# A change to a kernel

A Trainium2 kernel in raw Bass. Each change is traced through the code before it is run; then its result is given, and at the end why.

## The inputs

From the reference program:

~~~python
kernel_name = 'mk_gnn_resnorm_d1_gnn_r8_0c96a6'
_drawn_inputs = setup_inputs
def setup_inputs(seed: int=0):
    np.random.seed(seed)
    _w = jnp.asarray
    def _rec_inputs():
        import jax
        import jax.numpy as jnp
        _gk = jax.random.key(seed)
        x = -0.0006008 + 1.001 * jax.random.normal(jax.random.fold_in(_gk, 1), (6250, 128), jnp.float32)
        src = jax.random.randint(jax.random.fold_in(_gk, 2), (200000,), 0, 6250, jnp.int32)
        dst = jax.random.randint(jax.random.fold_in(_gk, 3), (200000,), 0, 6250, jnp.int32)
        _o = jnp.argsort(dst, stable=True)
        src = src[_o]
        dst = dst[_o]
        edge_type_65 = jax.random.randint(jax.random.fold_in(_gk, 12), (200000,), 0, 65, jnp.int32)
        return (x, src, dst, edge_type_65)
    x, src, dst, edge_type_65 = _rec_inputs()
    def _L0_gnn_setup():
        import jax, jax.numpy as jnp
        import numpy as np
        EPS = 1e-05
        key = jax.random.key(seed)
        ks = jax.random.split(key, 10)
        N, E, F_IN, F_OUT, R = (2500, 80000, 128, 128, 65)
        x = jax.random.normal(ks[0], (N, F_IN), dtype=jnp.float32)
        edge_index = jax.random.randint(ks[1], (2, E), 0, N, dtype=jnp.int64)
        edge_type = jax.random.randint(ks[2], (E,), 0, R, dtype=jnp.int64)
        s = 1.0 / np.sqrt(F_IN)
        W_rel = jax.random.normal(ks[3], (R, F_IN, F_OUT), dtype=jnp.float32) * s
        W_root = jax.random.normal(ks[4], (F_IN, F_OUT), dtype=jnp.float32) * s
        bias = jax.random.normal(ks[5], (F_OUT,), dtype=jnp.float32) * s
        W_res = jax.random.normal(ks[6], (F_IN, F_OUT), dtype=jnp.float32) * s
        b_res = jax.random.normal(ks[7], (F_OUT,), dtype=jnp.float32) * s
        gamma = jnp.ones((F_OUT,), dtype=jnp.float32)
        beta = jnp.zeros((F_OUT,), dtype=jnp.float32)
        return {'x': x, 'edge_index': edge_index, 'edge_type': edge_type, 'W_rel': W_rel, 'W_root': W_root, 'bias': bias, 'W_res': W_res, 'b_res': b_res, 'gamma': gamma, 'beta': beta}
    _L0_gnn_all = _L0_gnn_setup()
    _L0_gnn_in = {k: v for k, v in _L0_gnn_all.items() if k in ('W_rel', 'W_root', 'bias', 'W_res', 'b_res', 'gamma', 'beta')}
    del _L0_gnn_all
    return {'x': x, 'src': src, 'dst': dst, 'edge_type_65': edge_type_65, 'L0_gnn_W_rel': _L0_gnn_in['W_rel'], 'L0_gnn_W_root': _L0_gnn_in['W_root'], 'L0_gnn_bias': _L0_gnn_in['bias'], 'L0_gnn_W_res': _L0_gnn_in['W_res'], 'L0_gnn_b_res': _L0_gnn_in['b_res'], 'L0_gnn_gamma': _L0_gnn_in['gamma'], 'L0_gnn_beta': _L0_gnn_in['beta']}
def setup_inputs(seed=0):
    import zlib
    import numpy as np
    out = dict(_drawn_inputs(seed))
    spreads = {'L0_gnn_gamma': (1.0, 0.2), 'L0_gnn_beta': (0.0, 0.1)}
    factors = {}
    for name, (base, spread) in spreads.items():
        noise = np.random.default_rng([zlib.crc32(name.encode()), seed]).standard_normal(out[name].shape)
        drawn = base * np.exp(spread * noise) if base else spread * noise
        out[name] = jnp.asarray(drawn.astype(out[name].dtype))
    for name, factor in factors.items():
        out[name] = (out[name] * factor).astype(out[name].dtype)
    return out
~~~

## The kernel

This version passes the check below. Parts that the changes do not touch are left out, as marked.

~~~python
from contextlib import ExitStack
import concourse.bass as bass
from concourse import mybir
import numpy as np
F32 = mybir.dt.float32
F32R = mybir.dt.float32r
BF16 = mybir.dt.bfloat16
F16 = mybir.dt.float16
I32 = mybir.dt.int32
ALU = mybir.AluOpType
ACT = mybir.ActivationFunctionType
AX = mybir.AxisListType
ENG = mybir.EngineType
P = 128
GC = 32
TC = 128
SLOTS = 6
WIN = 138
# ... lines 19 to 29 stand in the diff
DVE_READ = 36
DVE_SEG = 40
DVE_CMP = 76
DVE_SUM = 94
DVE_W = 96
WARM = 20
DROWS = 3
PE_ROWS = 108
DVE_COLS = 114
PE_OFFS = 116
# ... lines 40 to 45 left out
def gnn(nc, x, src, dst, et, w_rel, w_root, bias, w_res, b_res, gamma, beta, out):
    N, F = x.shape
    E = src.shape[0]
    R = w_rel.shape[0]
    assert F == P and w_rel.shape[1] == P and w_rel.shape[2] == P
    NCH = ceil_div(E, P)
    ELAST = E - (NCH - 1) * P
    G = ceil_div(NCH, GC)
    NPAIR = G
    NTL = ceil_div(NCH, TC)
    NR = NCH - (NTL - 1) * TC
    GT = TC // GC
    GLAST = ceil_div(NR, GC)
    assert NTL >= 2 and NPAIR >= 3 and 0 < ELAST < P
    W6 = SLOTS * R
    OW = (SLOTS + 1) * R + 1
    GN = WIN + SLOTS
    PREG = GN * R
    XT = N // P
    NREM = N - XT * P
    assert XT % 4 == 0 and 0 < NREM
    XPIECE = XT // 4
    NROOT = XT // 4 + 1
    AGG = 1024 + (XT + 1) * 3 * F
# ... lines 70 to 83 left out
    NB = NT // BG
    assert NB * BG == NT and NB > 3
    BNC = 250
    assert N % BNC == 0
    EARLY = N // BNC - 1
    LAST_G = NPAIR - 1
    xtab = nc.dram_tensor("xtab", (N, 2 * F), F32, kind="Internal").ap()
    hinit = nc.dram_tensor("hinit", (P, N), F32, kind="Internal").ap()
    def last_of_group(c):
        return c % GC == GC - 1 or c == NCH - 1
# ... lines 94 to 100 stand in the diff
        def pb(name, shape, dt):
            return ctx.enter_context(nc.psum_tensor(name, shape, dt))
        def sem(name):
            return ctx.enter_context(nc.semaphore(name))
        wsb = sb("wsb", [P, R * F], F32)
        agg = sb("agg", [P, AGG], F32)
        H = sb("H", [P, N + WIN], F32)
        xg = [sb(f"xg{s}", [P, 2 * F], F32R) for s in range(RING)]
        onehot = [sb(f"onehot{s}", [P, OW], F32R) for s in range(NOH)]
        srcr = sb("srcr", [P, P], I32)
# ... lines 111 to 120 left out
        srcf = sb("srcf", [P, P], F32)
# ... lines 122 to 126 left out
        vT = [sb(f"vT{s}", [P, TC], F32) for s in range(2)]
        segT = [sb(f"segT{s}", [P, TC], F32) for s in range(2)]
        srcT = [sb(f"srcT{s}", [P, TC], I32) for s in range(2)]
        offrow = [sb(f"offrow{s}", [1, TC], I32) for s in range(2)]
        brow = sb("brow", [1, NTL * GT], I32)
        lastg = sb("lastg", [P, NTL * GT], F32)
        NFL = 2 * NTL + NTL * GT
# ... lines 134 to 138 left out
        wsum = sb("wsum", [P, F], F32)
        wroot = sb("wroot", [P, F], F32)
        wres = sb("wres", [P, F], F32)
# ... lines 142 to 152 left out
        NS = 3
        lst = sb("lst", [P, NS, BG, 6], F32)
        lmv = sb("lmv", [P, NS, BG, 2], F32)
        lrs = sb("lrs", [P, NS, 4, BG], F32)
        (B_BIAS, B_RES, GAM, BET, BSUM, BAD, MV, STD, SCL, SHF) = (0, 1, 2, 3, 4, 5, 6, 8, 9, 10)
        (T_B, T_NEXT, T_B65, T_LAST, T_BG, T_OFF, T_LASTG, T_OFF2, T_RISE) = range(9)
        XST = (XT + 1) * 2 * F
        XS0 = 512
        XN0 = XS0 + XST
        XN1 = XN0 + (XT + 1) * F
        assert XS0 + 3 * XPIECE * 2 * F >= PREG and XN0 >= PREG and XN1 + 512 == AGG >= 2 * PREG
        pieces = agg[:, XS0:XN0].rearrange("p (t f) -> p t f", f=2 * F)
        stage = agg[:, XS0:XN0].bitcast(F32R).rearrange("p (t f) -> p t f", f=2 * F)
# ... lines 166 to 172 stand in the diff
        oo = [agg[:, PREG + (NT + s * BG) * P:PREG + (NT + (s + 1) * BG) * P].rearrange("p (t f) -> p t f", f=F)
              for s in range(2)]
        assert (NT + 2 * BG) * P <= PREG
        gdst = agg[:, 0:GK].bitcast(I32)
        get = agg[:, GK:2 * GK].bitcast(I32)
        gkeys = agg[:, 2 * GK:3 * GK]
        gjunk = agg[:, 3 * GK:4 * GK]
        assert 4 * GK <= PREG
        gint = srcr[:, 0:3]
        gcol = tcol
        gkey = tcol[:, 4:5]
        gcnt = prod[:, 0:NGK + 1]
        grel = segr[:, 0:R]
        gdl = srcf[:, 0:NBLK]
# ... lines 187 to 201 left out
        TURN_PAIR = PE_ROWS // GC
        tally = tb[CNT_PAIR % 2]
        turn = tb[TURN_PAIR % 2]
        assert TC % (4 * GC) == 0 and SB % 8 == 0
        assert DVE_CMP > PE_CMP and DVE_CMP % GC > 10 and DVE_SUM // GC == CNT_PAIR
        assert PE_CMP + 2 * NCMP <= DVE_SUM and DVE_OFFS // GC == TURN_PAIR and PE_ROWS % GC > 10
        def pair_of_count(t):
            return (t - 1) * TC // GC + CNT_PAIR
        def pair_of_turn(t):
            return (t - 1) * TC // GC + TURN_PAIR
        rows_in = sem("rows_in")
        x_in = [sem(f"x_in{s}") for s in range(5)]
        w_in = sem("w_in")
        wroot_in = sem("wroot_in")
        small_in = sem("small_in")
        cleared = sem("cleared")
        consts = sem("consts")
        hi_rdy = sem("hi_rdy")
        lo_rdy = sem("lo_rdy")
        tab_out = sem("tab_out")
        tab_rest = sem("tab_rest")
# ... lines 223 to 230 stand in the diff
        cmp_used = sem("cmp_used")
        count_rdy = sem("count_rdy")
        raw_free = sem("raw_free")
        turn_ps = sem("turn_ps")
        colsT_rdy = sem("colsT_rdy")
        offc_rdy = sem("offc_rdy")
        off_ps = sem("off_ps")
        offs_rdy = sem("offs_rdy")
        oh_rdy = sem("oh_rdy")
        gath = [sem(f"gath{s}") for s in range(RING)]
        agg_ps = sem("agg_ps")
# ... lines 242 to 305 left out
        def registers(ap, engine, hi):
            return nc.values_load_multi_w_load_instructions(
                ap, engines=[engine], min_val=0, max_val=hi, skip_runtime_bounds_check_because=CLAMPED)[1]
        def both_paths(eng, fast, general):
            eng.wait_ge(flag_rdy, 1)
            bad = eng.value_load(flag[0:1, 0:1], min_val=0, max_val=P)
            with eng.If(bad == 0):
                fast()
            with eng.Else():
                general()
        def each_chunk(eng, one_chunk):
            with eng.Fori(0, NCH - 1) as i:
# ... lines 318 to 325 stand in the diff
        @block.sync
        def _(sp):
            def load_rows(t):
                a, n = t * TC * P, TC * P
# ... lines 330 to 338 stand in the diff
                            sp.dma_start(tile[1:TC, 0:P], rows(vec, HALO, n - HALO)).then_inc(rows_in, 16)
                        else:
                            sp.dma_start(tile[:, 0:P], rows(vec, a - HALO, a - HALO + n)).then_inc(rows_in, 16)
                        sp.dma_start(tile[:, P:HW], rows(vec, a + HALO, a + HALO + n)).then_inc(rows_in, 16)
                    return
                m = NR - 1
                b = a + m * P
                sp.dma_start(srcr[0:m, :], rows(src, a, b)).then_inc(rows_in, 16)
                sp.dma_start(srcr[m:m + 1, 0:ELAST], src[b:E].rearrange("(a e) -> a e", a=1)).then_inc(rows_in, 16)
                for tile, vec in ((dsth, dst), (eth, et)):
# ... lines 349 to 355 stand in the diff
                sp.dma_start(xnat[:, lo:hi, :], x[0:XT * P, :].rearrange("(p t) f -> p t f", t=XT)[:, lo:hi, :]
                             ).then_inc(x_in[q], 16)
            sp.wait_ge(cleared, 4)
            sp.dma_start(xnat[0:NREM, XT, :], x[XT * P:N, :]).then_inc(x_in[4], 16)
            sp.dma_start(wroot[:], w_root).then_inc(wroot_in, 16)
            sp.dma_start(wres[:], w_res).then_inc(wroot_in, 16)
            for c, a in ((B_BIAS, bias), (B_RES, b_res), (GAM, gamma), (BET, beta)):
                sp.dma_start(col(c), colvec(a)).then_inc(small_in, 16)
            for q in range(5):
                sp.wait_ge(lo_rdy, q + 1)
                sp.wait_ge(hi_rdy, q + 1)
                if q < 4:
                    lo, hi = q * XPIECE, (q + 1) * XPIECE
                    sp.dma_start(xtab[0:XT * P, :].rearrange("(p t) f -> p t f", t=XT)[:, lo:hi, :],
                                 pieces[:, lo:hi, :]).then_inc(tab_out if q < 3 else tab_rest, 16)
                else:
                    sp.dma_start(xtab[XT * P:N, :], pieces[0:NREM, XT, :]).then_inc(tab_rest, 16)
            sp.dma_start(wsb[:, 0:WLO * F].rearrange("p (r f) -> p r f", f=F),
# ... lines 374 to 380 stand in the diff
            sp.wait_ge(root_h, NROOT - UP)
            sp.dma_start(hinit, H[:, 0:N]).then_inc(hinit_out, 16)
            for t in range(2, NTL):
                sp.wait_ge(raw_free, t)
                load_rows(t)
            def fast():
                pass
            def general():
                sp.wait_ge(hinit_out, 16)
                sp.wait_ge(h_add, NPAIR - 2)
                sp.dma_start(H[:, 0:N], hinit).then_inc(g_hin, 16)
                def one_chunk(i, n):
                    sp.wait_ge(g_turn, i + 1)
                    sp.sem_inc(sp_turn)
                    for k, a in enumerate((src, dst, et)):
                        sp.dma_start(gint[0:n, k:k + 1],
                                     a[bass.ds(i * P, n)].rearrange("(p a) -> p a", a=1)).then_inc(g_in, 16)
                    def block(j, m, lo):
                        sp.wait_ge(g_used, i * (NGK + 1) + j + 1)
                        sp.sem_inc(sp_turn)
                        for tile, vec in ((gdst, dst), (get, et)):
                            sp.dma_start(tile[:, 0:m], vec[lo].rearrange("(a e) -> a e", a=1).to_broadcast([P, m])
                                         ).then_inc(g_blk, 16)
                    with sp.Fori(0, NGK) as j:
                        block(j, GK, bass.ds(j * GK, GK))
# ... lines 406 to 412 left out
            def rows(a, b, n):
                return a[b * BG * P:b * BG * P + n * P, :].rearrange("(t p) f -> p t f", p=P)
            for b in range(NB):
# ... lines 416 to 418 left out
                if b < NB - 1:
                    sp.dma_start(rows(out, b, BG), oo[s]).then_inc(o_out[s], 16)
                else:
                    sp.dma_start(rows(out, b, BG - 1), oo[s][:, 0:BG - 1, :]).then_inc(o_out[s], 16)
# ... lines 423 to 426 left out
        def _(pool):
            nc.gpsimd.memset(dsth[:, 0:P], -1).then_inc(cleared, 1)
            nc.gpsimd.memset(eth[:, 0:P], 0).then_inc(cleared, 1)
            nc.gpsimd.iota(dpad[:], [[1, P]], base=N + 100, channel_multiplier=0).then_inc(cleared, 1)
            nc.gpsimd.memset(xnat[:, XT, :], 0.0).then_inc(cleared, 1)
            nc.gpsimd.memset(ones[:], 1.0).then_inc(consts, 1)
            pool.wait_ge(consts, 1)
            nc.gpsimd.affine_select(out=ident[:], in_=ones[:], compare_op=ALU.is_equal, fill=0.0, base=0,
                                    pattern=[[-1, P]], channel_multiplier=1).then_inc(consts, 1)
            nc.gpsimd.affine_select(out=sel[:].rearrange("p (g k) -> p g k", k=GC),
                                    in_=ones[:].rearrange("p (g k) -> p g k", k=GC), compare_op=ALU.is_equal, fill=0.0,
                                    base=0, pattern=[[-GC, GT], [0, GC]], channel_multiplier=1).then_inc(consts, 1)
            nc.gpsimd.affine_select(out=self_[:], in_=ones[:, 0:GT], compare_op=ALU.is_equal, fill=0.0, base=0,
                                    pattern=[[-GC, GT]], channel_multiplier=1).then_inc(consts, 1)
            for s in range(2):
                nc.gpsimd.affine_select(out=sell[s][:], in_=ones[:, 0:GT], compare_op=ALU.is_equal, fill=0.0,
                                        base=1 - GC, pattern=[[-GC, GT]], channel_multiplier=1).then_inc(consts, 1)
            pool.wait_ge(consts, 6)
            nc.gpsimd.affine_select(out=sell[1][:, GLAST - 1:GLAST], in_=ones[:, 0:1], compare_op=ALU.is_equal,
                                    fill=0.0, base=1 - NR, pattern=[[0, 1]], channel_multiplier=1).then_inc(consts, 1)
            nc.gpsimd.memset(H[:, N:N + WIN], 0.0).then_inc(consts, 1)
            nc.gpsimd.iota(iota3[:], [[IW, 3], [1, IW + 1]], base=0, channel_multiplier=0,
                           allow_small_or_imprecise_dtypes=True).then_inc(consts, 1)
# ... lines 450 to 469 stand in the diff
                def one_chunk(i, n):
                    pool.wait_ge(g_in, 48 * (i + 1))
                    pool.sem_inc(pool_turn)
                    pool.indirect_dma_start(
                        out=gx[:], out_offset=None, in_=x,
                        in_offset=bass.IndirectOffsetOnAxis(ap=gint[:, 0:1], axis=0)).then_inc(g_x, 16)
                each_chunk(pool, one_chunk)
            both_paths(pool, fast, general)
        @block.tensor
        def _(pe):
            def sum_matches(t, j):
# ... lines 481 to 486 left out
                for g in range(h * SB // 8, (h + 1) * SB // 8):
                    for back in range(2):
# ... lines 489 to 491 left out
                        rows = bass.AP(tensor=full.tensor, offset=full.offset + at + 4 * g * step,
                                       ap=[list(full.ap[0]), [step, 4], [1, P]])
                        ins = nc.tensor.matmul(tally[:].rearrange("p (k e) -> p k e", e=P), identb[:], rows,
                                               start=(j == 0 and g == 0 and back == 0),
                                               stop=(j == NCMP - 1 and g == SB // 4 - 1 and back == 1))
                ins.then_inc(cmp_used, 1)
            def turn_rows(t):
# ... lines 499 to 502 left out
                nc.tensor.transpose(turn[:, 0:P], vrow[:], ident[:])
                nc.tensor.transpose(turn[:, P:2 * P], segr[:], ident[:])
                if t >= 1:
                    nc.tensor.transpose(turn[:, 2 * P:3 * P], srcf[:], ident[:])
                nc.tensor.matmul(turn[:, 3 * P:3 * P + 1], sel[:], tc(T_B), start=True, stop=True).then_inc(turn_ps, 1)
            def turn_offsets(t):
                pe.wait_ge(offc_rdy, t + 1)
                nc.tensor.matmul(turn[0:1, 0:P], tc(T_OFF2), ident[:], start=True, stop=True)
                nc.tensor.matmul(turn[0:1, P:P + GT], tc(T_B), self_[:], start=True, stop=True)
                nc.tensor.matmul(turn[:, 2 * P:2 * P + GT], lastm[:], sell[t == NTL - 1][:], start=True,
                                 stop=True).then_inc(off_ps, 1)
            def root_transpose(b):
# ... lines 515 to 527 left out
                for k in range(n):
                    ins = nc.tensor.transpose(root_bank(b)[0][:, k * P:(k + 1) * P], xnat[:, 4 * b + k, :], ident[:])
                ins.then_inc(root_tr, 1)
            def root_product(b):
                n = 4 if b < NROOT - 1 else 1
                if b == 0:
                    pe.wait_ge(wsum_rdy, 1)
                if NXT <= b < UP:
                    pe.wait_ge(up_h, b - NXT + 1)
                if b > UP:
                    pe.wait_ge(root_h, b - UP)
                pe.wait_ge(root_xT, b + 1)
# ... lines 540 to 550 stand in the diff
                elif c < NRB:
                    pe.wait_ge(up_h, UP - NPS + c + 1)
                else:
                    pe.wait_ge(evac, c - NRB + 1)
# ... lines 555 to 574 stand in the diff
            def transform(p, lo, hi):
# ... lines 576 to 582 stand in the diff
                        pe.wait_ge(h_add, p - 1)
                    for t in range(1, NTL):
                        if p == pair_of_turn(t):
                            pe.wait_ge(offs_rdy, t + 1)
                        if p == pair_of_count(t):
# ... lines 588 to 599 stand in the diff
            root_transpose(1)
            sum_matches(0, 2)
            sum_matches(0, 3)
            root_transpose(2)
            root_product(0)
            sum_matches(0, 4)
            sum_matches(0, 5)
            root_product(1)
            root_product(2)
            root_transpose(3)
# ... lines 610 to 618 left out
            for c in range(NCH):
                p, i, t, k = c // GC, c % GC, c // TC, c % TC
                aggregate(c)
                if p >= 1 and i >= 2:
                    n = pair_len(p) - 2
                    lo, hi = R * (i - 2) // n, R * (i - 1) // n
                    if hi > lo:
                        transform(p - 1, lo, hi)
# ... lines 627 to 631 left out
                if t + 1 < NTL:
# ... lines 633 to 641 left out
            def fast():
                transform(NPAIR - 1, 0, R)
            def general():
                def one_chunk(i, n):
# ... lines 646 to 648 left out
                    for q in range(GMM):
                        hi = min(512, R * F - 512 * q)
                        if q >= 1:
                            pe.wait_ge(g_st, i * GMM + q)
                        nc.tensor.matmul(ps[q % 4][:, 0:hi], gxT[:], wsb[:, 512 * q:512 * q + hi], start=True,
# ... lines 654 to 676 left out
        def _(act):
            def evacuate(c, off):
                p = g = c // GC
                n = SLOTS + 1 if last_of_group(c) else SLOTS
                act.wait_ge(agg_ps, c + 1)
# ... lines 682 to 685 left out
                nc.scalar.activation(agg_group(g)[:, :, bass.ds(off, n)],
                                     ps[c % NRB][:, 0:n * R].rearrange("f (n r) -> f r n", r=R), ACT.Copy).then_inc(evac, 1)
            def root_copy(b):
                n = 4 if b < NROOT - 1 else 1
                act.wait_ge(root_tr, b + 1)
                if NXT <= b < UP:
                    act.wait_ge(root_ps, b - NXT + 1)
                if b >= UP:
                    act.wait_ge(root_ps, b - 1)
                nc.scalar.activation(root_x(b)[:, 0:n * P], root_bank(b)[0][:, 0:n * P], ACT.Copy).then_inc(root_xT, 1)
            def root_up(b):
                act.wait_ge(root_ps, b + 1)
                o, i = root_nodes(b)
                nc.scalar.activation(o, i, ACT.Identity, bias=col(BSUM), scale=1.0).then_inc(up_h, 1)
            def split(q):
# ... lines 701 to 709 stand in the diff
            for q in range(5):
                split(q)
# ... lines 712 to 733 stand in the diff
                t, k = c // TC, c % TC
                if k == 0:
                    act.wait_ge(offs_rdy, t + 1)
                if c % 4 == 0:
                    offs = registers(offrow[t % 2][0:1, k:k + 4], ENG.Activation, WIN - 1)
                if c == GC:
                    act.wait_ge(root_tr, NROOT)
# ... lines 741 to 748 stand in the diff
                pass
            def general():
                def one_chunk(i, n):
                    act.wait_ge(g_tr, i + 1)
                    nc.scalar.activation(gxT[:], tb[0][:, 0:P], ACT.Copy).then_inc(g_xT, 1)
                each_chunk(act, one_chunk)
            both_paths(act, fast, general)
            act.wait_ge(norm_rdy, 1)
            nc.scalar.activation(col(STD), col(STD), ACT.Sqrt).then_inc(std_rdy, 1)
            act.wait_ge(norm_rdy, 2)
# ... lines 759 to 764 left out
            def scale_rows(b):
# ... lines 766 to 768 left out
                for t in range(BG - DROWS):
                    n = NLAST if b * BG + t == NT - 1 else P
                    ins = nc.scalar.activation(oo[b % 2][0:n, t, :], rows_ps(b, t)[0:n, :], ACT.Identity,
                                               bias=lrs[0:n, b % NS, 3, t:t + 1], scale=lrs[0:n, b % NS, 2, t:t + 1])
                ins.then_inc(o_rdy, 1)
# ... lines 774 to 783 left out
        def _(dve):
            steps = [0]
            def step(ins):
                ins.then_inc(dstep, 1)
                steps[0] += 1
                return steps[0]
            def split(q):
                lo, hi = (q * XPIECE, (q + 1) * XPIECE) if q < 4 else (XT, XT + 1)
                dve.wait_ge(hi_rdy, q + 1)
# ... lines 793 to 802 stand in the diff
                if t >= 1:
                    dve.wait_ge(turn_ps, t)
                    dve.wait_ge(off_ps, t)
# ... lines 806 to 814 stand in the diff
                prod_at = step(nc.vector.tensor_scalar(prod[:], dsth[:], tc(T_B), float(R), ALU.subtract, ALU.mult))
                rise_at = step(nc.vector.tensor_tensor(tc(T_RISE), tc(T_NEXT), tc(T_B), ALU.subtract))
                return wide_at, prod_at, rise_at
            def segments_of(t, wide_at, prod_at, rise_at):
                last = int(t == NTL - 1)
                dve.wait_ge(dstep, prod_at)
                nc.vector.scalar_tensor_tensor(out=rel[:], in0=prod[:], scalar=1.0, in1=eth[:], op0=ALU.mult, op1=ALU.add)
                if t >= 1:
                    dve.wait_ge(up_h, UP)
                    nc.vector.scalar_tensor_tensor(out=keys[:, 0:EW], in0=prod[:, 0:EW], scalar=1.0, in1=eth[:, 0:EW],
                                                   op0=ALU.mult, op1=ALU.add)
                seg_at = step(nc.vector.scalar_tensor_tensor(out=segr[:], in0=prod[:, HALO:EW], scalar=1.0, in1=eth[:, HALO:EW], op0=ALU.mult, op1=ALU.add))
                nc.vector.tensor_scalar(carry[:], dsth[:, HALO:EW], tc(T_NEXT), notlast[:, last:last + 1],
                                        ALU.is_equal, ALU.mult)
                dve.wait_ge(dstep, wide_at)
                low_at = step(nc.vector.scalar_tensor_tensor(out=low[:], in0=low[:], scalar=1.0, in1=wide[:], op0=ALU.mult, op1=ALU.add))
                dve.wait_ge(dstep, seg_at)
                nc.vector.scalar_tensor_tensor(out=move[:], in0=eth[:, HALO:EW], scalar=float(W6), in1=segr[:],
                                               op0=ALU.add, op1=ALU.subtract).then_inc(raw_free, 1)
# ... lines 834 to 836 left out
                move_at = step(nc.vector.scalar_tensor_tensor(out=move[:], in0=move[:], scalar=1.0, in1=carry[:], op0=ALU.mult, op1=ALU.mult))
                dve.wait_ge(dstep, move_at)
                seg_at = step(nc.vector.scalar_tensor_tensor(out=segr[:], in0=segr[:], scalar=1.0, in1=move[:], op0=ALU.mult, op1=ALU.add))
                return low_at, seg_at
            def shifted(s, n, w):
                full = rel[:]
                return bass.AP(tensor=full.tensor, offset=full.offset + s, ap=[list(full.ap[0]), [1, n], [1, w]])
            def compare(t, j):
                h, n = j % 2, SB // 2
                lo = HALO - (j + 1) * n
                o = same[:, h * n * EW:(h + 1) * n * EW].rearrange("p (k e) -> p k e", e=EW)[:, :, lo:EW]
                here = (keys if t >= 1 else rel)[:, lo:EW].rearrange("p (a e) -> p a e", a=1).to_broadcast([P, n, EW - lo])
                if t * NCMP + j >= 2:
                    dve.wait_ge(cmp_used, t * NCMP + j - 1)
                nc.vector.scalar_tensor_tensor(out=o, in0=here, scalar=1.0, in1=shifted(lo + j * n + 1, n, EW - lo),
                                               op0=ALU.mult, op1=ALU.is_equal).then_inc(cmp_rdy, 1)
# ... lines 853 to 856 left out
            def weights(t, low_at):
# ... lines 858 to 864 left out
                over_at = step(nc.vector.scalar_tensor_tensor(out=low[:], in0=low[:], scalar=1.0, in1=wide[:], op0=ALU.mult, op1=ALU.add))
                dve.wait_ge(dstep, at)
                at = step(nc.vector.tensor_scalar(vrow[:], vrow[:], SCALE, None, ALU.mult))
                dve.wait_ge(dstep, over_at)
                nc.vector.tensor_reduce(flags[:, 2 * t:2 * t + 1], low[:], AX.X, ALU.max).then_inc(rows_rdy, 1)
            def columns_of(t):
                s = t % 2
                dve.wait_ge(turn_ps, t + 1)
                if t >= 2:
                    dve.wait_ge(agg_ps, TC * (t - 1))
                nc.vector.tensor_copy(vT[s][:], turn[:, 0:P])
                ins = nc.vector.tensor_copy(segT[s][:], turn[:, P:2 * P])
                if t >= 1:
                    ins = nc.vector.tensor_copy(srcT[s][:], turn[:, 2 * P:3 * P])
                ins.then_inc(colsT_rdy, 1)
                at = step(nc.vector.tensor_copy(tc(T_BG), turn[:, 3 * P:3 * P + 1]))
                dve.wait_ge(dstep, at)
                nc.vector.tensor_tensor(tc(T_OFF), tc(T_B), tc(T_BG), ALU.subtract)
                at = step(nc.vector.tensor_tensor(tc(T_LASTG), tc(T_LAST), tc(T_BG), ALU.subtract))
                dve.wait_ge(dstep, at)
                nc.vector.tensor_scalar(tc(T_OFF2), tc(T_OFF), 0.0, float(WIN - 1), ALU.max, ALU.min)
                nc.vector.tensor_scalar(lastm[:], ones[:], tc(T_LASTG), None, ALU.mult).then_inc(offc_rdy, 1)
            def offsets_of(t):
                s, lo, hi = t % 2, t * GT, (t + 1) * GT
                dve.wait_ge(off_ps, t + 1)
                if t >= 2:
                    dve.wait_ge(evac, TC * (t - 1))
                nc.vector.tensor_copy(offrow[s][:], turn[0:1, 0:P])
                nc.vector.tensor_copy(brow[0:1, lo:hi], turn[0:1, P:P + GT])
                nc.vector.tensor_copy(lastg[:, lo:hi], turn[:, 2 * P:2 * P + GT])
                if t == LAST_G // GT:
                    at = P + LAST_G % GT
                    nc.vector.tensor_scalar(flags[0:1, NFL:NFL + 1], turn[0:1, at:at + 1], float(EARLY * BNC), None,
                                            ALU.is_lt)
                nc.vector.tensor_scalar(flags[:, 2 * NTL + lo:2 * NTL + hi], turn[:, 2 * P:2 * P + GT], float(WIN - 1),
                                        None, ALU.is_gt).then_inc(offs_rdy, 1)
            def one_hot(c):
                t, k, o = c // TC, c % TC, c % NOH
                if k == 0:
                    dve.wait_ge(colsT_rdy, t + 1)
                if c >= NOH:
                    dve.wait_ge(agg_ps, c - NOH + 2)
                nc.vector.tensor_scalar(onehot[o][:].rearrange("p (a b) -> p a b", a=3), iota3[:, :, 0:IW], segT[t % 2][:, k:k + 1], vT[t % 2][:, k:k + 1],
                                        ALU.is_equal, ALU.mult).then_inc(oh_rdy, 1)
# ... lines 909 to 912 left out
            def add_group(g):
# ... lines 914 to 917 left out
                    dve.wait_ge(hinit_out, 16)
                else:
                    dve.wait_ge(h_add, g)
                base = registers(brow[0:1, g:g + 1], ENG.DVE, N - 1)[0]
                nc.vector.scalar_tensor_tensor(out=tmph[:], in0=iota3[:, 0, 0:WIN], scalar=lastg[:, g:g + 1],
                                               in1=tb[g % 2][:, 0:WIN], op0=ALU.is_le,
                                               op1=ALU.mult).then_inc(h_tmp, 1)
                dve.wait_ge(h_tmp, g + 1)
                h = H[:, bass.ds(base, WIN)]
# ... lines 927 to 932 stand in the diff
            dve.wait_ge(dstep, at)
            at = step(nc.vector.tensor_scalar(notlast[:], notlast[:], -1.0, 1.0, ALU.mult, ALU.add))
# ... lines 935 to 942 stand in the diff
                compare(0, 2 * q + 1)
                split(q)
                if q == 1:
                    dve.wait_ge(small_in, 64)
                    dve.wait_ge(wroot_in, 32)
                    bsum_at = step(nc.vector.tensor_tensor(col(BSUM), col(B_BIAS), col(B_RES), ALU.add))
                    nc.vector.tensor_tensor(wsum[:], wroot[:], wres[:], ALU.add).then_inc(wsum_rdy, 1)
            split(4)
# ... lines 951 to 966 stand in the diff
                    add_group(p - 2)
                if t + 1 < NTL:
                    if k == DVE_READ:
                        wide_at, prod_at, rise_at = rows_of(t + 1)
                    if k == DVE_SEG:
                        low_at, seg_at = segments_of(t + 1, wide_at, prod_at, rise_at)
                    if DVE_CMP <= k < DVE_CMP + 2 * NCMP and k % 2 == 0:
                        compare(t + 1, (k - DVE_CMP) // 2)
                    if k == DVE_SUM:
                        count(t + 1)
# ... lines 977 to 982 left out
                if c == NCH - GC:
                    dve.wait_ge(offs_rdy, NTL)
# ... lines 985 to 989 left out
            def block_stats(lo, hi):
                for c in range(lo, hi):
# ... lines 992 to 1001 left out
            def general():
                NST = 8
                dve.wait_ge(agg_ps, NCH)
                dve.wait_ge(evac, NCH)
                dve.wait_ge(g_hin, 16)
                nc.vector.tensor_scalar(gblk, iota3[:, 0, 0:NBLK], -float(HB), None, ALU.mult).then_inc(g_used, 1)
# ... lines 1008 to 1012 left out
                def one_chunk(i, n):
# ... lines 1014 to 1017 left out
                    nc.vector.scalar_tensor_tensor(out=gkey, in0=gint[:, 1:2], scalar=float(R), in1=gint[:, 2:3],
                                                   op0=ALU.mult, op1=ALU.add).then_inc(g_step, 1)
                    dve.wait_ge(g_step, st + 3)
                    nc.vector.tensor_scalar(gdl, gblk, gcol[:, 1:2], None, ALU.add).then_inc(g_step, 1)
                    for j in range(NGK + 1):
                        m = GK if j < NGK else GREM
                        dve.wait_ge(g_blk, 32 * (i * (NGK + 1) + j + 1))
                        nc.vector.scalar_tensor_tensor(out=gkeys[:, 0:m], in0=gdst[:, 0:m], scalar=float(R),
                                                       in1=get[:, 0:m], op0=ALU.mult, op1=ALU.add).then_inc(g_key, 1)
# ... lines 1027 to 1036 left out
                    nc.vector.tensor_scalar(grel, iota3[:, 0, 0:R], gcol[:, 0:1], gcol[:, 3:4], ALU.is_equal,
                                            ALU.mult).then_inc(g_step, 1)
                    dve.wait_ge(g_step, st + 8)
                    dve.wait_ge(g_step, st + 6)
                    adds = R - GMM
                    r = a = 0
                    for q in range(GMM):
                        dve.wait_ge(g_mm, i * GMM + q + 1)
                        m = min(4, R - 4 * q)
                        for k in range(m):
                            part = ps[q % 4][:, k * F:(k + 1) * F]
                            if r == 0:
                                ins = nc.vector.tensor_scalar(gmsg[:], part, grel[:, 0:1], None, ALU.mult)
                            else:
# ... lines 1051 to 1054 left out
                                ins = nc.vector.scalar_tensor_tensor(out=gmsg[:], in0=part, scalar=grel[:, r:r + 1],
                                                                     in1=gmsg[:], op0=ALU.mult, op1=ALU.add)
                            r += 1
                            if k == m - 1:
                                ins.then_inc(g_st, 1)
                            else:
                                ins.then_inc(g_msg, 1)
# ... lines 1062 to 1090 left out
            def row_scales(b):
# ... lines 1092 to 1096 left out
                nc.vector.scalar_tensor_tensor(out=lrs[:, s, 3, :], in0=lmv[:, s, :, 0], scalar=-1.0,
                                               in1=lrs[:, s, 2, :], op0=ALU.mult, op1=ALU.mult).then_inc(lnorm_rdy, 1)
            def scale_last_rows(b):
# ... lines 1100 to 1102 left out
                for t in range(BG - DROWS, BG):
                    n = NLAST if b * BG + t == NT - 1 else P
                    ins = nc.vector.tensor_scalar(oo[b % 2][0:n, t, :], rows_ps(b, t)[0:n, :], lrs[0:n, b % NS, 2, t:t + 1],
                                                  lrs[0:n, b % NS, 3, t:t + 1], ALU.mult, ALU.add)
                ins.then_inc(d_rdy, 1)
            step = [0]
            def tail():
# ... lines 1110 to 1118 left out
                nc.vector.tensor_tensor(col(SCL), col(SCL), col(GAM), ALU.mult).then_inc(bn_step, 1)
                dve.wait_ge(bn_step, k0 + 3)
                nc.vector.tensor_tensor(col(SHF), col(MV), col(SCL), ALU.mult).then_inc(bn_step, 1)
                dve.wait_ge(bn_step, k0 + 4)
                nc.vector.tensor_tensor(col(SHF), col(BET), col(SHF), ALU.subtract).then_inc(norm_rdy, 1)
# ... lines 1124 to 1138 left out
_INS = ['x', 'src', 'dst', 'edge_type_65', 'L0_gnn_W_rel', 'L0_gnn_W_root', 'L0_gnn_bias', 'L0_gnn_W_res',
# ... lines 1140 to 1155 left out
~~~

## The check

Each version is built for the chip and then run in the instruction-level simulator with its race detector on. The run must end, and the outputs must be finite and agree with the reference within bounds. A version can fail by a data race, a semaphore race, a deadlock, NaN or inf, wrong values, a read of memory that it has not written, or a refusal by the build. The simulator fills memory that was never written with NaN and refuses most reads of bytes that still belong to an earlier tile.

## Change 1, to the kernel above

~~~diff
--- before.py
+++ after.py
@@ -19,11 +19,10 @@
 HALO = 64
 SB = 16
 RING = 18
+FX = 34
 NOH = 10
 NPS = 6
 NRB = 5
-HI_AHEAD = 12
-LO_AHEAD = 4
 UP = 6
 CMAX = 12
 PE_CMP = 70
@@ -94,7 +93,7 @@
     def pair_len(p):
         return min(GC, NCH - p * GC)
     def row_loads(t):
-        return 8 + 5 * t if t < NTL - 1 else 8 + 5 * (NTL - 2) + 7
+        return 7 + 5 * t if t < NTL - 1 else 7 + 5 * (NTL - 2) + 7
     with ExitStack() as ctx:
         def sb(name, shape, dt):
             return ctx.enter_context(nc.sbuf_tensor(name, shape, dt))
@@ -166,7 +165,7 @@
         xnat = agg[:, XN0:XN1].rearrange("p (t f) -> p t f", f=F)
         rest = agg[:, XN1:AGG]
         head = agg[:, 0:XS0]
-        WLO = R - RING
+        WLO = R - FX
         first_x = wsb[:, WLO * F:R * F].rearrange("p (c f) -> p c f", f=F)
         xTs = [xT, rest[:, 0:512], head[:, 0:512]]
         xin = agg[:, PREG:PREG + NT * P].rearrange("p (t f) -> p t f", f=F)
@@ -223,8 +222,8 @@
         srcf_rdy = sem("srcf_rdy")
         src_ps = sem("src_ps")
         src_rdy = sem("src_rdy")
-        first_hi = sem("first_hi")
-        first_lo = sem("first_lo")
+        src_in = sem("src_in")
+        first_in = [sem(f"first_in{c}") for c in range(FX)]
         rows_rdy = sem("rows_rdy")
         identb_rdy = sem("identb_rdy")
         cmp_rdy = sem("cmp_rdy")
@@ -318,8 +317,15 @@
                 one_chunk(i, P)
             one_chunk(NCH - 1, ELAST)
         GMM = ceil_div(R, 4)
-        def rows_in_sbuf(c):
-            return xg[c % RING]
+        def row_parts(c):
+            return 1 if c < FX else 2
+        def rows_in_sbuf(c, part):
+            if c < FX:
+                return first_x[:, c, :]
+            return xg[(c - FX) % RING][:, part * F:(part + 1) * F]
+        def marks(c, lo, hi):
+            m = onehot[c % NOH][:, lo:hi]
+            return m.bitcast(F32) if c < FX else m
         def agg_group(g):
             base = (g % 2) * PREG
             return agg[:, base:base + PREG].rearrange("f (r n) -> f r n", r=R)
@@ -330,9 +336,12 @@
                 def rows(vec, lo, hi):
                     return vec[lo:hi].rearrange("(c e) -> c e", e=P)
                 if t == 0:
+                    sp.dma_start(srcr[:], rows(src, a, a + n)).then_inc(src_in, 16)
+                    sp.wait_ge(cleared, 3)
                     sp.dma_start(dend[:], dst[E - 1:E].rearrange("(a e) -> a e", a=1).to_broadcast([P, 1])).then_inc(rows_in, 16)
                 if t < NTL - 1:
-                    sp.dma_start(srcr[:], rows(src, a, a + n)).then_inc(rows_in, 16)
+                    if t >= 1:
+                        sp.dma_start(srcr[:], rows(src, a, a + n)).then_inc(rows_in, 16)
                     for tile, vec in ((dsth, dst), (eth, et)):
                         if t == 0:
                             sp.dma_start(tile[0:1, HALO:P], vec[0:HALO].rearrange("(a e) -> a e", a=1)).then_inc(rows_in, 16)
@@ -349,7 +358,6 @@
                     sp.dma_start(tile[0:NR, 0:P], rows(vec, a - HALO, E)).then_inc(rows_in, 16)
                     sp.dma_start(tile[0:m, P:HW], rows(vec, a + HALO, E)).then_inc(rows_in, 16)
                 sp.dma_start(dsth[m:m + 1, P:HW], dpad[0:1, :]).then_inc(rows_in, 16)
-            sp.wait_ge(cleared, 3)
             load_rows(0)
             for q in range(4):
                 lo, hi = q * XPIECE, (q + 1) * XPIECE
@@ -374,7 +382,7 @@
                          w_rel[0:WLO].rearrange("r p f -> p r f")).then_inc(w_in, 16)
             sp.wait_ge(raw_free, 1)
             load_rows(1)
-            sp.wait_ge(first_lo, RING)
+            sp.wait_ge(agg_ps, FX + 1)
             sp.dma_start(wsb[:, WLO * F:R * F].rearrange("p (r f) -> p r f", f=F),
                          w_rel[WLO:R].rearrange("r p f -> p r f")).then_inc(w_in, 16)
             sp.wait_ge(up_h, UP)
@@ -450,20 +458,21 @@
             nc.gpsimd.memset(rest, 0.0).then_inc(consts, 1)
             nc.gpsimd.memset(head, 0.0).then_inc(consts, 1)
             pool.wait_ge(src_rdy, 1)
-            for c in range(RING):
+            for c in range(FX):
                 pool.indirect_dma_start(
                     out=first_x[:, c, :], out_offset=None, in_=x,
-                    in_offset=bass.IndirectOffsetOnAxis(ap=srcT[0][:, c:c + 1], axis=0)).then_inc(gath[c], 16)
+                    in_offset=bass.IndirectOffsetOnAxis(ap=srcT[0][:, c:c + 1], axis=0)).then_inc(first_in[c], 16)
             pool.wait_ge(tab_out, 16 * 3)
             pool.wait_ge(tab_rest, 16 * 2)
-            for c in range(RING, NCH):
-                t, k = c // TC, c % TC
+            for c in range(FX, NCH):
+                t, k, i = c // TC, c % TC, c - FX
                 if k == 0:
                     pool.wait_ge(colsT_rdy, t + 1)
-                pool.wait_ge(agg_ps, c - RING + 2)
+                if i >= RING:
+                    pool.wait_ge(agg_ps, c - RING + 2)
                 pool.indirect_dma_start(
-                    out=xg[c % RING][:], out_offset=None, in_=xtab.bitcast(F32R),
-                    in_offset=bass.IndirectOffsetOnAxis(ap=srcT[t % 2][:, k:k + 1], axis=0)).then_inc(gath[c % RING], 16)
+                    out=xg[i % RING][:], out_offset=None, in_=xtab.bitcast(F32R),
+                    in_offset=bass.IndirectOffsetOnAxis(ap=srcT[t % 2][:, k:k + 1], axis=0)).then_inc(gath[i % RING], 16)
             def fast():
                 pass
             def general():
@@ -540,11 +549,10 @@
                 nc.tensor.matmul(root_bank(b)[1][:, 0:n * P], wsum[:], root_x(b)[:, 0:n * P], start=True,
                                  stop=True).then_inc(root_ps, 1)
             def aggregate(c):
-                o = c % NOH
-                if c < RING:
-                    pe.wait_ge(first_lo, c + 1)
+                if c < FX:
+                    pe.wait_ge(first_in[c], 16)
                 else:
-                    pe.wait_ge(gath[c % RING], 16 * (c // RING + 1))
+                    pe.wait_ge(gath[(c - FX) % RING], 16 * ((c - FX) // RING + 1))
                 pe.wait_ge(oh_rdy, c + 1)
                 if c < NXT:
                     pe.wait_ge(root_xT, UP - NXT + c + 1)
@@ -555,20 +563,19 @@
                 w = OW if last_of_group(c) else W6
                 carried = c % GC > 0
                 bank = ps[c % NRB]
+                n_own, n_carry = row_parts(c), row_parts(c - 1) if carried else 0
                 def own_sum(part):
-                    rows = rows_in_sbuf(c)[:, part * F:(part + 1) * F]
-                    return nc.tensor.matmul(bank[:, 0:w], rows, onehot[o][:, 0:w], start=(part == 0), stop=(part == 1 and not carried))
+                    return nc.tensor.matmul(bank[:, 0:w], rows_in_sbuf(c, part), marks(c, 0, w), start=(part == 0),
+                                            stop=(part == n_own - 1 and part >= n_carry))
                 def carry_sum(part):
-                    rows = rows_in_sbuf(c - 1)[:, part * F:(part + 1) * F]
-                    return nc.tensor.matmul(bank[:, 0:R + 1], rows, onehot[(c - 1) % NOH][:, W6:W6 + R + 1],
-                                            start=False, stop=(part == 1))
-                own_sum(0)
-                if carried:
-                    carry_sum(0)
-                    own_sum(1)
-                    carry_sum(1).then_inc(agg_ps, 1)
-                else:
-                    own_sum(1).then_inc(agg_ps, 1)
+                    return nc.tensor.matmul(bank[:, 0:R + 1], rows_in_sbuf(c - 1, part), marks(c - 1, W6, W6 + R + 1),
+                                            start=False, stop=(part == n_carry - 1 and part >= n_own - 1))
+                for part in range(2):
+                    if part < n_own:
+                        ins = own_sum(part)
+                    if part < n_carry:
+                        ins = carry_sum(part)
+                ins.then_inc(agg_ps, 1)
             def pair_rhs(p, r):
                 a = (p % 2) * PREG
                 return agg[:, a:a + PREG].rearrange("f (r n) -> f r n", r=R)[:, r, 0:WIN]
@@ -576,7 +583,7 @@
                 if lo == 0:
                     pe.wait_ge(evac, min((p + 1) * GC, NCH))
                     if p == 0:
-                        pe.wait_ge(w_in, 32)
+                        pe.wait_ge(w_in, 16)
                     if p == 1:
                         pe.wait_ge(root_h, NROOT - UP)
                     if p >= 2:
@@ -588,12 +595,15 @@
                             pe.wait_ge(count_rdy, t + 1)
                 o = tb[p % 2][:, 0:WIN]
                 for r in range(lo, hi):
+                    if p == 0 and r == WLO:
+                        pe.wait_ge(w_in, 32)
                     ins = nc.tensor.matmul(o, wsb[:, r * F:(r + 1) * F], pair_rhs(p, r), start=(r == 0), stop=(r == R - 1))
                 if hi == R:
                     ins.then_inc(trans_ps, 1)
-            pe.wait_ge(consts, 7)
+            pe.wait_ge(consts, 2)
             pe.wait_ge(srcf_rdy, 1)
             nc.tensor.transpose(turn[:, 2 * P:3 * P], srcf[:], ident[:]).then_inc(src_ps, 1)
+            pe.wait_ge(consts, 7)
             sum_matches(0, 0)
             sum_matches(0, 1)
             root_transpose(0)
@@ -701,9 +711,6 @@
                 lo, hi = (q * XPIECE, (q + 1) * XPIECE) if q < 4 else (XT, XT + 1)
                 act.wait_ge(x_in[q], 16)
                 nc.scalar.activation(stage[:, lo:hi, 0:F], xnat[:, lo:hi, :], ACT.Copy).then_inc(hi_rdy, 1)
-            def first_rows(c):
-                act.wait_ge(gath[c], 16)
-                nc.scalar.activation(xg[c][:, 0:F], first_x[:, c, :], ACT.Copy).then_inc(first_hi, 1)
             act.wait_ge(consts, 1)
             nc.scalar.activation(cols[:, 15:16], ones[:, 0:1], ACT.Copy)
             act.wait_ge(cleared, 3)
@@ -712,22 +719,16 @@
             act.wait_ge(consts, 11)
             root_copy(0)
             root_copy(1)
-            first_rows(0)
-            first_rows(1)
             root_copy(2)
             root_up(0)
             root_up(1)
             root_up(2)
             root_copy(3)
-            first_rows(2)
-            first_rows(3)
             root_copy(4)
             root_copy(5)
             root_up(3)
             root_up(4)
             root_up(5)
-            for c in range(4, HI_AHEAD):
-                first_rows(c)
             act.wait_ge(tab_out, 16 * 3)
             offs = ()
             for c in range(NCH):
@@ -741,8 +742,6 @@
                     act.wait_ge(root_ps, NROOT)
                     act.wait_ge(tab_rest, 16 * 2)
                 evacuate(c, offs[c % 4])
-                if c + HI_AHEAD < RING:
-                    first_rows(c + HI_AHEAD)
                 if c % 4 == 0 and UP + c // 4 < NROOT:
                     root_copy(UP + c // 4)
             def fast():
@@ -793,10 +792,6 @@
                 nc.vector.scalar_tensor_tensor(out=stage[:, lo:hi, F:2 * F], in0=xnat[:, lo:hi, :], scalar=1.0,
                                                in1=stage[:, lo:hi, 0:F], op0=ALU.mult,
                                                op1=ALU.subtract).then_inc(lo_rdy, 1)
-            def first_rest(c):
-                dve.wait_ge(first_hi, c + 1)
-                nc.vector.scalar_tensor_tensor(out=xg[c][:, F:2 * F], in0=first_x[:, c, :], scalar=1.0,
-                                               in1=xg[c][:, 0:F], op0=ALU.mult, op1=ALU.subtract).then_inc(first_lo, 1)
             def rows_of(t):
                 d = dsth[:, HALO:EW]
                 dve.wait_ge(rows_in, 16 * row_loads(t))
@@ -806,9 +801,8 @@
                 nc.vector.tensor_tensor(tc(T_NEXT), dsth[:, EW:EW + 1], dend[:], ALU.min)
                 nc.vector.tensor_tensor(tc(T_LAST), dsth[:, EW - 1:EW], dend[:], ALU.min)
                 b_at = step(nc.vector.tensor_copy(tc(T_B), dsth[:, HALO:HALO + 1]))
-                ins = nc.vector.tensor_copy(srcf[:], srcr[:])
-                if t == 0:
-                    ins.then_inc(srcf_rdy, 1)
+                if t >= 1:
+                    nc.vector.tensor_copy(srcf[:], srcr[:])
                 nc.vector.scalar_tensor_tensor(out=low[:], in0=dsth[:, HALO + 1:EW + 1], scalar=1.0, in1=d, op0=ALU.mult, op1=ALU.is_lt)
                 wide_at = step(nc.vector.scalar_tensor_tensor(out=wide[:], in0=dsth[:, 0:P], scalar=1.0, in1=d, op0=ALU.mult, op1=ALU.is_ge))
                 dve.wait_ge(dstep, b_at)
@@ -927,6 +921,10 @@
                 nc.vector.scalar_tensor_tensor(out=h, in0=tmph[:], scalar=1.0 / SCALE, in1=h, op0=ALU.mult,
                                                op1=ALU.add).then_inc(h_add, 1)
             nc.vector.memset(flags[:, NFL:NFL + 1], 0.0)
+            dve.wait_ge(src_in, 16)
+            nc.vector.tensor_copy(srcf[:], srcr[:]).then_inc(srcf_rdy, 1)
+            dve.wait_ge(src_ps, 1)
+            nc.vector.tensor_copy(srcT[0][:], turn[:, 2 * P:3 * P]).then_inc(src_rdy, 1)
             dve.wait_ge(consts, 7)
             nc.vector.tensor_reduce(notlast[:, 0:1], sell[0][:], AX.X, ALU.add)
             at = step(nc.vector.tensor_reduce(notlast[:, 1:2], sell[1][:], AX.X, ALU.add))
@@ -935,8 +933,6 @@
             dve.wait_ge(dstep, at)
             low_at, seg_at = segments_of(0, *rows_of(0))
             nc.vector.tensor_copy(identb[:], ident[:]).then_inc(identb_rdy, 1)
-            dve.wait_ge(src_ps, 1)
-            nc.vector.tensor_copy(srcT[0][:], turn[:, 2 * P:3 * P]).then_inc(src_rdy, 1)
             dve.wait_ge(dstep, seg_at)
             for q in range(HALO // SB):
                 compare(0, 2 * q)
@@ -951,16 +947,12 @@
             count(0)
             weights(0, low_at)
             columns_of(0)
-            for c in range(LO_AHEAD):
-                first_rest(c)
             offsets_of(0)
             dve.wait_ge(consts, 9)
             dve.wait_ge(dstep, bsum_at)
             for c in range(NCH):
                 p, i, t, k = c // GC, c % GC, c // TC, c % TC
                 one_hot(c)
-                if c + LO_AHEAD < RING:
-                    first_rest(c + LO_AHEAD)
                 if 6 <= c < 6 + 4 * (NROOT - UP) and c % 4 == 2:
                     root_add(UP + (c - 6) // 4)
                 if p >= 2 and i == 6:
~~~

### Trace

1. Hunks in order.
 - Constants: `FX = 34` in, `HI_AHEAD` and `LO_AHEAD` out.
 - `row_loads`: 8 becomes 7.
 - `WLO = R - FX`: with R = 65 this is 31 (was 47), so `first_x` covers wsb blocks 31..64.
 - Semaphores: `src_in` and 34 `first_in` replace `first_hi` and `first_lo`.
 - Helpers: `row_parts`, `rows_in_sbuf(c, part)`, `marks`.
 - SP: srcr of tile 0 is loaded ahead of `cleared`; the second wsb load waits on `agg_ps`.
 - Pool: 34 direct gathers, then the ring indexed by `c - FX`.
 - PE: `aggregate` takes one or two parts; `transform` waits `w_in` at 16 and later at 32; the early transpose waits consts 2.
 - ACT and DVE: `first_rows` and `first_rest` removed; the src conversion moves to the front of DVE.

2. Does the row count agree? For t = 0 the loads on `rows_in` are dend, then for each of dsth and eth the pieces `[0:1, HALO:P]`, `[1:TC, 0:P]` and `[:, P:HW]`. That is 1 + 3*2 = 7. Tile 1 adds srcr plus 2*2 = 5, total 12 = 7 + 5. The printed `row_loads` matches. Tile 1 is issued after `raw_free` 1, which DVE raises after its wait for 7*16 = 112, so the counts of two tiles cannot mix.

3. Can the early srcr be overwritten, or read too soon? DVE does `dve.wait_ge(src_in, 16)`, then copies srcr to srcf with `srcf_rdy`. PE waits `srcf_rdy` and transposes with `src_ps`; DVE waits `src_ps`, and only later raises `raw_free`, on which the next srcr load waits. The copy has therefore completed before srcr is rewritten. `load_rows(0)` still waits `cleared` 3 before touching dsth and eth, which Pool memsets.

4. Is `ident` written at consts 2? Pool raises 1 for `ones`, waits for it, then raises 2 with `ident`. Later increments come from the same Pool queue, which the Trainium skill's tensor page describes as strict FIFO per Q7. PE's transpose lands in `turn` columns 256..383, where turn = tb[108//32 % 2] = tb[1]. Early `sum_matches` writes tally = tb[94//32 % 2] = tb[0], another tensor, so DVE's copy of turn does not share it. No wait cycle appears: DVE needs src_ps, PE needs consts 2 and srcf_rdy, and Pool needs neither before it reaches the gathers.

5. Ring slots. Chunk 34 has i = 0 and uses xg[0] at gath 16; chunk 51 uses xg[17]. Nothing else writes xg now, so the missing wait for i < 18 is harmless. Chunk 52 has i = 18 and uses xg[0]; it waits `agg_ps` >= 36. Chunk 34's last reader is aggregate(35) through the carry, which raises agg_ps to 36. PE waits gath 32 for chunk 52. A middle trip, c = 128: i = 94, slot 4, wait agg_ps 112, last reader aggregate(111). These agree. `colsT_rdy` is taken at c = 128, and tile 0's srcT comes from `src_rdy`.

6. PSUM groups.
 - c = 0: one own part, no carry; start, and stop since 0 >= 0.
 - c = 1: own(0) does not stop (0 >= 1 is false); carry(0) stops (0 >= 0).
 - c = 32: not carried, a single matmul.
 - c = 34: own(0) starts, carry(0) does not stop (0 >= 1 is false), own(1) stops (1 >= 1).
 - c = 36: own(0), carry(0), own(1), carry(1), the last stopping.
 Carry columns 0..65 lie inside the 390 or 456 columns that own(0) wrote. Types pair up: first_x is F32 with `marks` bitcast to F32, and xg is F32R with F32R marks, the carry of chunk 33 included. Each gather has its own `first_in` at 16.

7. Does the second weight load overwrite first_x too early? SP waits `agg_ps` >= 35, raised by aggregate(34), which contains the last read of first_x[33] through the carry. Closed: wsb blocks 31..64 are free by then. PE reads block 31 only after `w_in` 32.

8. Can PE block on weights that SP will not send? transform(0) starts after aggregate(34) (i = 2, n = 30, hi = 65*1//30 = 2). Its `w_in` 32 wait comes at r = 31, i = 16, c = 48. SP needs raw_free 1 and agg_ps 35, both raised before that. hinit then needs root_h, and DVE needs `hinit_out` only near c = 70. No cycle.

9. Which increments can meet the new `pe.wait_ge(w_in, 16)`? SP issues load A (blocks 0..30) with `.then_inc(w_in, 16)`, then waits `raw_free` 1, issues load_rows(1), waits `agg_ps` 35, and issues load B (blocks 31..64), also on `w_in`. None of those waits observes A's completion. aggregate(0..34) reads first_x, onehot and banks, never wsb blocks 0..30, so `agg_ps` 35 says nothing of A. PE reaches its `w_in` 16 wait right after issuing aggregate(34) and also waits for `evac` 32, which does not depend on A either. B may be issued as soon as aggregate(34) completes, before or during that wait.

10. Is issue order on SP a rescue? The Trainium skill's DMA page says that a DMA increments in pieces as its engines finish, and that two in-flight DMAs sharing a semaphore can fill one another's count; completion is not FIFO per issuing engine. So 16 may consist of part of A and part of B, and PE may read `wsb[:, r*F:(r+1)*F]` for r = 0 while A is not fully landed. The old code waited only for the sum 32, which has no such ambiguity. The passing code also splits `tab_out` and `tab_rest` so that each partial count has its own semaphore. Nothing printed orders A's landing before B's issue, so the wait at 16 is ambiguous.

11. Could the rest fail sooner? The removed `first_hi` and `first_lo` waits guarded only xg slots that those engines wrote, and these writes are gone. The semaphore total grows by 33; the full total cannot be formed from the printed lines. Lines 242 to 305 and 610 to 618 are left out; no printed line there or elsewhere waits on `w_in` before transform(0).

12. Weighing: dataflow, ring, PSUM flags and ordering into first_x hold. The one fault is `w_in` at 16 with two unordered DMAs incrementing it. In time A probably lands long before B, so values would likely be right, but a checker of semaphore order should object to the wait itself. The same hole is also an unordered read of wsb, yet its cause is the semaphore. The forecast is a semaphore race.

Verdict before the run: it fails with a semaphore race (chance of passing: 10 in 100).

### Result

The version failed with a semaphore race.

~~~text
SemaphoreRace: SP (I-96) increments semaphore 106:w_in from 16 to 32 and is not ordered after PE (I-6885)'s wait for it >= 16, which can be met by SP (I-88) (incremented it to 16) and also by this update: on hardware the wait may pass after either.
~~~

## Trying a fix

Step 9 of the trace already found this. SP (I-88) is the load of blocks 0 to 30, which brings 106:w_in to 16. SP (I-96) is the load of blocks 31 to 64, which takes it to 32. PE (I-6885) is `pe.wait_ge(w_in, 16)`. SP has to see the first increment before the second load.

~~~diff
--- before.py
+++ after.py
@@ -384,4 +384,5 @@
             load_rows(1)
             sp.wait_ge(agg_ps, FX + 1)
+            sp.wait_ge(w_in, 16)
             sp.dma_start(wsb[:, WLO * F:R * F].rearrange("p (r f) -> p r f", f=F),
                          w_rel[WLO:R].rearrange("r p f -> p r f")).then_inc(w_in, 16)
~~~

With SP waiting for `w_in` 16, the second load is ordered after the increment that PE's wait counts, so 16 can mean only blocks 0 to 30. PE's wait for 32 still covers both loads. No semaphore is added. The first load is already issued and waits for nothing later, so no cycle appears. The remaining risk is a fault hidden behind the first message, above all in the new gathers, the mixed matmul groups or lines left out. Chance of passing: 87 in 100.

The patched version passed the check.

The pass confirms that `sp.wait_ge(w_in, 16)` clears the semaphore race and that no second fault hid behind it in the simulator; the patched version was not run on a chip. The wait cures the fault: `w_in` at 16 now stands for the first load alone. It gives up having both `wsb` loads in flight, and SP's later loads wait behind it too. A semaphore of its own for the second load would keep that overlap.

## Why change 1 failed

The rule is in the message and on the Trainium skill's DMA page: two DMAs in flight on one semaphore can fill each other's count. A later increment is safe if it is ordered after the wait, or after the increments that the wait counts; the patch supplies the second order.

The kernel before the change put both loads on `w_in` as well, but waited only for their sum. With the wait at 16 of the changed version, a chip could read block 0 of `wsb` before it lands. The first load is issued far earlier, so this is probably rare; it was not run on a chip.

The trace in hindsight. Steps 9 and 10 decided it, and what they say of `w_in` holds. A side remark of step 9 is inexact: aggregate(34) also reads `xg[0]`, and the matmuls write the banks; neither touches `wsb` blocks 0 to 30.

Step 11 is false: the removed waits "guarded only xg slots that those engines wrote". SP's `sp.wait_ge(first_lo, RING)` also kept the second weight load from overwriting `first_x`, which lies in `wsb`; `agg_ps` at 35 now does that, as step 7 found.

The unordered read of `wsb` named in step 12 has the same cause and is absent from the patched version. The pass bears out the ring slots, PSUM flags, early transpose and semaphore total of steps 4 to 8 and 11 for the checker only. Step 11 left the total open, because lines are left out.

To carry over. When a wait for the sum of several DMAs on one semaphore is split into earlier partial waits, check that each later DMA is issued only after the earlier wait has passed or after the increments that it counts have arrived, or that each partial count has its own semaphore.
